# A change to a kernel

A Trainium2 kernel in raw Bass for eight cores. Each change is traced through the code before it is run; then its result is given, and at the end why.

## The inputs

From the reference program:

~~~python
kernel_name = 'mk_sandwich_d1_jaxref_2048_db4f90'
def setup_inputs(seed: int = 0):
    np.random.seed(seed)
    _w = jnp.asarray
    def _L0_attn_setup():
        import jax, jax.numpy as jnp
        import numpy as np
        N_HEADS = 32
        N_KV_HEADS = 8
        ROPE_THETA = 10000.0
        def _rope(x):
            B, S, H, D = x.shape
            inv_freq = 1.0 / ROPE_THETA ** (jnp.arange(0, D, 2, dtype=jnp.float32) / D)
            ang = jnp.arange(S, dtype=jnp.float32)[:, None] * inv_freq[None, :]
            cos = jnp.cos(ang)[None, :, None, :].astype(x.dtype)
            sin = jnp.sin(ang)[None, :, None, :].astype(x.dtype)
            x1 = x[..., 0::2]
            x2 = x[..., 1::2]
            r1 = x1 * cos - x2 * sin
            r2 = x1 * sin + x2 * cos
            return jnp.stack([r1, r2], axis=-1).reshape(B, S, H, D)
        key = jax.random.key(seed)
        ks = jax.random.split(key, 5)
        dim, kv_dim = (2048, 512)
        B, S = (2, 1024)
        s = 0.02
        return {'x': jax.random.normal(ks[0], (B, S, dim), dtype=jnp.float32), 'wq': jax.random.normal(ks[1], (dim, dim), dtype=jnp.float32) * s, 'wk': jax.random.normal(ks[2], (dim, kv_dim), dtype=jnp.float32) * s, 'wv': jax.random.normal(ks[3], (dim, kv_dim), dtype=jnp.float32) * s, 'wo': jax.random.normal(ks[4], (dim, dim), dtype=jnp.float32) * s}
    _L0_attn_in = _L0_attn_setup()
    def _L0_ffn_setup():
        import jax, jax.numpy as jnp
        import numpy as np
        @jax.custom_vjp
        def ste_sign(x):
            return jnp.sign(x)
        def _ste_fwd(x):
            return (jnp.sign(x), None)
        def _ste_bwd(_, g):
            return (g,)
        ste_sign.defvjp(_ste_fwd, _ste_bwd)
        D_MODEL = 2048
        D_HIDDEN = 8192
        key = jax.random.key(seed)
        k_x, k_up, k_dn = jax.random.split(key, 3)
        x = jax.random.normal(k_x, (2, 2048, D_MODEL), dtype=jnp.float32)
        up_weight = jax.random.normal(k_up, (D_HIDDEN, D_MODEL), dtype=jnp.float32) * 0.02
        down_weight = jax.random.normal(k_dn, (D_MODEL, D_HIDDEN), dtype=jnp.float32) * 0.02
        up_scale = jnp.ones((D_HIDDEN,), dtype=jnp.float32)
        down_scale = jnp.ones((D_MODEL,), dtype=jnp.float32)
        output_scale = jnp.ones((1,), dtype=jnp.float32)
        return {'x': x, 'up_weight': up_weight, 'down_weight': down_weight, 'up_scale': up_scale, 'down_scale': down_scale, 'output_scale': output_scale}
    _L0_ffn_in = _L0_ffn_setup()
    _d = {
        "L0_attn_x": _L0_attn_in["x"],
        "L0_attn_wq": _L0_attn_in["wq"],
        "L0_attn_wk": _L0_attn_in["wk"],
        "L0_attn_wv": _L0_attn_in["wv"],
        "L0_attn_wo": _L0_attn_in["wo"],
        "L0_ffn_up_weight": _L0_ffn_in["up_weight"],
        "L0_ffn_down_weight": _L0_ffn_in["down_weight"],
        "L0_ffn_up_scale": _L0_ffn_in["up_scale"],
        "L0_ffn_down_scale": _L0_ffn_in["down_scale"],
        "L0_ffn_output_scale": _L0_ffn_in["output_scale"],
    }
    _x0 = _d["L0_attn_x"]
    _d["L0_attn_x"] = jax.random.normal(jax.random.fold_in(jax.random.key(seed), 1), (2, 4096, 2048), dtype=_x0.dtype)
    del _x0
    return _d
~~~

## The kernel

This version passes the check below. Parts that the changes do not touch are left out, as marked.

~~~python
import numpy as np
from contextlib import ExitStack
import concourse.bass as bass
import concourse.mybir as mybir
from concourse.bass_utils import run_bass_kernel_spmd
F32 = mybir.dt.float32
BF16 = mybir.dt.bfloat16
AF = mybir.ActivationFunctionType
ALU = mybir.AluOpType
ENGINES = ("sync", "gpsimd", "tensor", "vector", "scalar")
KB = 1024
NT = 32
class Prog:
# ... lines 14 to 21 left out
    def sem(self, name):
        self.sems[name] = self.stack.enter_context(self.nc.semaphore(name))
        self.cnt[name] = 0
    def do(self, eng, fn, sig=None, inc=1):
# ... lines 26 to 31 left out
    def wait(self, eng, *toks):
        for tok in toks:
            if tok is None:
                continue
            sig, val = tok
            if val <= 0 or self.seen[eng].get(sig, 0) >= val:
                continue
            self.seen[eng][sig] = val
            self.buf[eng].append(("wait", sig, val))
    def now(self, sig):
        return (sig, self.cnt[sig])
    def v(self, fn):
        return self.do("vector", fn, "v")
    def s(self, fn):
        return self.do("scalar", fn, "s")
    def mm(self, out, lhsT, rhs, start, stop, sig=False):
        return self.do("tensor", lambda e: e.matmul(out, lhsT, rhs, start=start, stop=stop),
                       "t" if sig else None)
    def tr(self, out, in_, ident, sig=False):
        return self.do("tensor", lambda e: e.transpose(out, in_, ident), "t" if sig else None)
    def dma(self, eng, out, in_, sig):
        return self.do(eng, lambda e: e.dma_start(out=out, in_=in_), sig, 16)
    def flush(self):
        for eng in ENGINES:
# ... lines 56 to 68 left out
            {"sync": self.block.sync, "gpsimd": self.block.gpsimd, "tensor": self.block.tensor,
             "vector": self.block.vector, "scalar": self.block.scalar}[eng](body)
def build_nc():
# ... lines 72 to 79 stand in the diff
    ups = nc.dram_tensor("ups", [128, 64], F32, kind="ExternalInput")
    dns = nc.dram_tensor("dns", [1, 2048], F32, kind="ExternalInput")
    outsc = nc.dram_tensor("outsc", [1, 1], F32, kind="ExternalInput")
    csn = nc.dram_tensor("csn", [4096, 96], F32, kind="ExternalInput")
# ... lines 84 to 89 stand in the diff
    stack = ExitStack()
    with stack, nc.Block() as block:
        p = Prog(nc, block, stack)
# ... lines 93 to 99 stand in the diff
        epsb = at("epsb", 0.5, 1, F32)
        ebias = at("ebias", 0.5625, 1, F32)
        outs_sb = at("outs_sb", 0.625, 1, F32)
# ... lines 103 to 143 stand in the diff
        hid = [at("hida", Z + 48, 16 * 512, BF16), at("hidb", Z + 80, 16 * 512, BF16)]
        dacc = at("dacc", Z + 112, 8 * 2048, F32)
        sf_sb = at("sf_sb", Z + 176, 2048, F32)
        xr_lo = [at(f"xr_lo{i}", Z + kb, 2048, F32) for i, kb in enumerate((32, 40, 96, 104))]
        bst8 = at("bst8", 1.0625, 8 * 24, F32)
# ... lines 149 to 163 stand in the diff
            if t >= NT:
# ... lines 165 to 189 stand in the diff
        def ln_scalars(b, t_st):
            p.wait("vector", *t_st)
# ... lines 192 to 204 left out
        def front(t):
            if t >= NT:
                return
            b = t % 2
            p.wait("vector", t_x[t], bst_free[b])
            t_st = [p.v(lambda e, k=k: e.bn_stats(bst[b][:, k * 6:k * 6 + 6],
                                                  xb[b][:, k * 512:(k + 1) * 512])) for k in range(4)]
            ln_scalars(b, t_st)
            p.wait("scalar", t_x[t], xn_free[b])
            t_xn[t] = p.s(lambda e: e.activation(xn[b][:], xb[b][:], AF.Identity,
                                                 bias=mv[b][:, 4:5], scale=mv[b][:, 3:4]))
            bst_free[b] = t_xn[t]
# ... lines 217 to 223 stand in the diff
            b = t % 2
            own = t < 8
            toks = []
            for h in range(2):
                p.wait("tensor", t_xn[t], tp_free[h], t_id)
                t_tp = None
                for j in range(8):
                    ic = h * 8 + j
                    t_tp = p.tr(tpP[h][:, j * 128:(j + 1) * 128], xn[b][:, ic * 128:(ic + 1) * 128],
                                id_bf[:], sig=(j == 7))
                xn_free[b] = t_tp
# ... lines 235 to 393 stand in the diff
        ps2 = stack.enter_context(ExitStack())
        sc = [ps2.enter_context(nc.psum_tensor(f"sc{i}", [128, 1024], F32)) for i in range(3)]
# ... lines 396 to 402 stand in the diff
        t_pv = [None] * NS
        pv_free = [None]
        qt_used = {}
        now = [0]
        vec = [0.0]
        def s_mm(s):
            if s >= NS:
                return
            hf, pi, qs, k2 = steps[s]
            pp, j = pi // 4, pi % 4
            if k2 == 0 and qs == 0 and j == 0:
                for t in range(4 * hf, 4 * hf + 4):
# ... lines 415 to 421 stand in the diff
                    t_s[s] = p.mm(sc[s % 3][:, r * 512 + c * 256:r * 512 + c * 256 + 256],
                                  KT[64 * r:64 * r + 64, k0:k0 + 128],
                                  q_[64 * r:64 * r + 64, j * 512 + qs * 256:j * 512 + qs * 256 + 256],
                                  True, True, sig=(c == 1 and r == 1))
            qt_used[hf, pp] = t_s[s]
        def s_exp(s):
            if s >= NS:
                return
            p.wait("scalar", t_s[s], t_eb, t_pv[s - NE] if s >= NE else None)
            t_e[s] = p.s(lambda e: e.activation(ex[s % NE][:], sc[s % 3][:], AF.Exp,
                                                bias=ebias[:], scale=0.125))
        def s_pv(s):
            hf, pi, qs, k2 = steps[s]
            pp = pi // 4
            p.wait("tensor", t_e[s], t_ones, t_ones2)
            if k2 == 0:
# ... lines 438 to 444 stand in the diff
                        pv[:, r * 256:(r + 1) * 256], VT[:, o:o + 128],
                        ex[s % NE][:, r * 512 + c * 256:r * 512 + c * 256 + 256],
# ... lines 447 to 449 left out
        t_ao = {}
        def s_norm(s):
            hf, pi, qs, k2 = steps[s]
# ... lines 453 to 475 stand in the diff
        def load_blk(buf, dst, src, row, waits):
            t_wl[buf] = []
            for k in range(4):
                p.wait("gpsimd", *(waits[k] if waits else ()))
# ... lines 480 to 485 stand in the diff
            for ic in range(16):
# ... lines 487 to 519 stand in the diff
        xF_free = [None]
        yF_free = [None, None]
        bF_free = [None, None]
        xn2F_free = [None]
        t_x2T = [None] * 8
        t_n = [None] * 4
        def o_acc(t, q, grab):
# ... lines 527 to 529 left out
            p.wait("tensor", f_free[0])
            tk = None
            for ic in range(16):
                p.wait("tensor", t_wl["wf"][ic // 4], t_ao[0, ic])
                tk = p.mm(fP[:], aoT[0][:, ic * 512 + t * 128: ic * 512 + t * 128 + 128],
# ... lines 535 to 541 stand in the diff
            p.v(lambda e: e.tensor_copy(yF[b][:, q * 512:(q + 1) * 512], fP[:]))
            f_free[0] = p.v(lambda e: e.bn_stats(bst[b][:, q * 6:q * 6 + 6], fP[:]))
            yield from until(vec_busy(1.45))
        def o_scalars(b):
            p.wait("vector", p.now("v"))
# ... lines 547 to 552 left out
            yield
            p.wait("vector", t_nm)
        def o_norm(t):
# ... lines 556 to 562 stand in the diff
            t_y = p.v(lambda e: e.tensor_scalar(y[:], y[:], mv[b][:, 3:4], mv[b][:, 4:5], ALU.mult, ALU.add))
            vec_busy(1.4)
# ... lines 565 to 580 left out
            vec_busy(2.8)
# ... lines 582 to 588 stand in the diff
            yield from until(vec_busy(1.5))
            t_n[t] = t_
        def o_turn(t):
            if t_n[t] is None or t_x2T[t] is not None:
                return
            for h in range(2):
                p.wait("tensor", t_n[t], f_free[0])
                t_tp = None
# ... lines 597 to 604 stand in the diff
                    bass.AP(xn2T[0], h * 8 * 512 + t * 128, [[16 * 512, 128], [512, 8], [1, 128]]),
# ... lines 606 to 623 stand in the diff
            load_panels(2, "wp2", [wo_free[0][3][0]])
            for t in (2, 3):
                while t_x2T[t] is None:
# ... lines 627 to 636 stand in the diff
            p.wait("gpsimd", *waits)
            for k in range(4):
                t_wp[q] = p.dma("gpsimd", wo_q[q][:, k * 2048:(k + 1) * 2048],
                                wo[q * 128:(q + 1) * 128, k * 2048:(k + 1) * 2048], sig)
# ... lines 641 to 643 left out
        fill = fills()
        for s in range(3):
            s_mm(s)
        s_exp(0)
# ... lines 648 to 653 stand in the diff
            s_exp(g + 3)
# ... lines 655 to 657 left out
                s_norm(g + 1)
# ... lines 659 to 665 stand in the diff
        ps3 = stack.enter_context(ExitStack())
        woP = [ps3.enter_context(nc.psum_tensor(f"woP{i}", [128, 2048], F32)) for i in range(2)]
        wo_free2 = [t_e[NS - 1], p.now("v")]
        xres_free = [None, None]
        t_xn2 = [None] * 8
# ... lines 671 to 679 left out
        def stage_w(n, k, sl, eng="sync"):
            src, row = (upw, (n // 8) * 4 + n % 8) if n % 8 < 4 else (dnw, (n // 8) * 4 + n % 8 - 4)
            p.wait(eng, stg_free[sl])
# ... lines 683 to 698 left out
        def wo_mm(t):
# ... lines 700 to 703 left out
            def one(q, ic):
                p.wait("tensor", *(t_wl["wf"] if q == 0 else [t_wp[q]]))
                p.wait("tensor", t_ao[1, ic])
# ... lines 707 to 721 left out
        def wo_ln(t):
# ... lines 723 to 747 left out
            p.wait("sync", t_xn2[t])
        def wo_turn(t):
            b = t % 2
            wT = woP[b].ap().bitcast(BF16)
            p.wait("tensor", t_xn2[t])
            for h in range(2):
                o = 2048 + h * 1024
                t_tp = None
                for j in range(8):
                    ic = h * 8 + j
                    t_tp = p.tr(wT[:, o + j * 128:o + (j + 1) * 128], xn2[b][:, ic * 128:(ic + 1) * 128],
                                id_bf[:], sig=(j == 7))
                xn2_free[b] = t_tp
                p.wait("vector", t_tp)
# ... lines 762 to 766 left out
        p.wait("scalar", *att)
# ... lines 768 to 775 stand in the diff
        sign_w(0, 0, 0)
# ... lines 777 to 792 left out
        o_done = t_w[7][3]
# ... lines 794 to 797 left out
        t_da = {}
# ... lines 799 to 805 stand in the diff
        def up(n, hcl, s_):
            U = (n // 8) % 2
            hc = (n % 8) * 4 + hcl
            a = hc % 2
            tk = None
            p.wait("tensor", acc_free[U, a * 2 + s_])
            for ic in range(16):
                p.wait("tensor", t_sign[n, ic // 4])
                tk = p.mm(half[U][:, a * 1024 + s_ * 512: a * 1024 + (s_ + 1) * 512],
# ... lines 815 to 818 left out
            p.wait("vector", tk, t_ups, hid_free[s_])
# ... lines 820 to 884 left out
        p.wait("tensor", *t_x2T[0:4])
# ... lines 886 to 888 left out
        p.wait("sync", t_x2T[7])
# ... lines 890 to 894 left out
        p.wait("tensor", *t_x2T[4:8])
# ... lines 896 to 899 left out
        for qt in range(4):
            U = qt % 2
# ... lines 902 to 953 left out
        p.wait("sync", p.now("so"))
# ... lines 955 to 957 left out
    order = []
    for pp in range(4):
# ... lines 960 to 962 left out
def _tables(qc):
# ... lines 964 to 966 left out
    csn = np.zeros((4096, 96), np.float32)
# ... lines 968 to 971 left out
def make_in_maps(L0_attn_x, L0_attn_wq, L0_attn_wk, L0_attn_wv, L0_attn_wo,
# ... lines 973 to 975 left out
    def rows(w):
        return np.ascontiguousarray(np.asarray(w).reshape(16, 128, 512).transpose(1, 0, 2)).reshape(128, 8192)
    wq_h = np.asarray(L0_attn_wq).reshape(2048, 32, 64)[:, heads].reshape(16, 128, 4, 512)
# ... lines 979 to 985 stand in the diff
        np.asarray(L0_ffn_down_weight).reshape(4, 512, 4, 16, 128).transpose(2, 0, 4, 3, 1)).reshape(2048, 8192)
    ups = np.ascontiguousarray(np.asarray(L0_ffn_up_scale).reshape(64, 128).T)
    in_maps = []
    for c in range(8):
# ... lines 990 to 996 stand in the diff
            "csn": _tables(qc),
            "ident": np.eye(128, dtype=np.float32),
# ... lines 999 to 1009 left out
~~~

## The check

Each version is built for the chip and then run in the instruction-level simulator with its race detector on. The run must end, and the outputs must be finite and agree with the reference within bounds. A version can fail by a data race, a semaphore race, a deadlock, NaN or inf, wrong values, a read of memory that it has not written, or a refusal by the build. The simulator fills memory that was never written with NaN and refuses most reads of bytes that still belong to an earlier tile.

## Change 1, to the kernel above

~~~diff
--- before.py
+++ after.py
@@ -72,8 +72,7 @@
     nc = bass.Bass("TRN2", target_bir_lowering=False)
     x = nc.dram_tensor("x", [4096, 2048], F32, kind="ExternalInput")
     wq = nc.dram_tensor("wq", [4 * 128, 8192], F32, kind="ExternalInput")
-    wk = nc.dram_tensor("wk", [128, 8192], F32, kind="ExternalInput")
-    wv = nc.dram_tensor("wv", [128, 8192], F32, kind="ExternalInput")
+    wkv = nc.dram_tensor("wkv", [2 * 128, 8192], F32, kind="ExternalInput")
     wo = nc.dram_tensor("wo", [4 * 128, 8192], F32, kind="ExternalInput")
     upw = nc.dram_tensor("upw", [2048, 8192], F32, kind="ExternalInput")
     dnw = nc.dram_tensor("dnw", [2048, 8192], F32, kind="ExternalInput")
@@ -84,6 +83,7 @@
     ident = nc.dram_tensor("ident", [128, 128], F32, kind="ExternalInput")
     out = nc.dram_tensor("out", [1024, 2048], F32, kind="ExternalOutput")
     xr2sp = nc.dram_tensor("xr2sp", [1024, 2048], F32, kind="Internal")
+    xsp = nc.dram_tensor("xsp", [24 * 128, 2048], BF16, kind="Internal")
     base = ((nc.sbuf_base + 63) // 64) * 64
     def at(name, kb, cols, dt, parts=128):
         return nc.alloc_sbuf_tensor_at(name, [parts, cols], dt, offset=base + int(kb * KB))
@@ -93,7 +93,7 @@
         for s in ("t", "v", "s", "x0", "x1", "cs0", "cs1", "cs2", "cs3", "cso", "c0", "c1", "g", "idl", "wql",
                   "wa0", "wa1", "wa2", "wa3", "wb0", "wb1", "wb2", "wb3", "wf0", "wf1", "wf2", "wf3",
                   "wp1", "wp2", "wp3", "sg0", "sg1", "sg2", "sg3",
-                  "xr0", "xr1", "xr2", "xr3", "sp0", "sp1", "sp2", "so"):
+                  "xr0", "xr1", "xr2", "xr3", "sp0", "sp1", "sp2", "so", "xs0", "xs1", "xs2", "rl0", "rl1"):
             p.sem(s)
         id_bf = at("id_bf", 0, 128, BF16)
         ups_sb = at("ups_sb", 0.25, 64, F32)
@@ -103,41 +103,43 @@
         bst = [at(f"bst{i}", 0.6875 + 0.125 * i, 24, F32) for i in range(2)]
         mv = [at(f"mv{i}", 0.9375 + 0.0625 * i, 8, F32) for i in range(2)]
         cs_own = at("cs_own", 1.0625, 8 * 96, F32)
-        kqF = at("kqF", 4.0625, 512, BF16)
-        Z = 5.125
+        Z = 4.125
         KT = at("KT", Z, 4 * 4096, BF16)
-        VT = at("VT", Z + 32, 32 * 768, BF16)
+        VT = at("VT", Z + 32, 4 * 32 * 192, BF16)
         xnT_own = at("xnT_own", Z + 80, 16 * 1024, BF16)
         aoT = [at(f"aoT{i}", Z + 128 + 16 * i, 16 * 512, BF16) for i in range(2)]
-        QTa = [at(f"QTa{i}", Z + 160 + 4 * i, 4 * 512, BF16) for i in range(2)]
-        QTb = [at(f"QTb{i}", Z + 168 + 4 * i, 4 * 512, BF16) for i in range(4)]
-        wstg = [at(f"wstg{i}", Z + 48 + 8 * i, 2048, F32) for i in range(4)]
-        wq0_sb = at("wq0_sb", Z + 64, 16 * 512, BF16)
-        wk_sb = at("wk_sb", Z + 112, 16 * 512, BF16)
-        wv_sb = at("wv_sb", Z + 128, 16 * 512, BF16)
-        xb = [at(f"xb{i}", Z + 144 + 8 * i, 2048, F32) for i in range(2)]
-        xn = [at(f"xn{i}", Z + 172 + 4 * i, 2048, BF16) for i in range(2)]
-        xnT_rg = [at(f"xnT_rg{i}", Z + 180 + 4 * i, 2048, BF16) for i in range(2)]
-        rpS = [at(f"rpS{i}", Z + 188 + 2 * i, 512, F32) for i in range(2)]
-        kqS = [at(f"kqS{i}", Z + 192 + i, 512, BF16) for i in range(4)]
-        cs_rg = [at(f"cs_rg{i}", Z + 196 + 0.375 * i, 96, F32) for i in range(4)]
+        QT = [[at(f"QT{h}{i}", Z + 160 + 8 * h + 4 * i, 4 * 512, BF16) for i in range(2)] for h in range(2)]
+        wstg = [at(f"wstg{i}", Z + kb, 2048, F32) for i, kb in enumerate((56, 64, 72, 184))]
+        wkv0 = at("wkv0", Z + 112, 16 * 512, BF16)
+        wq0 = [at(f"wq0_{i}", Z + 128 + 16 * i, 16 * 512, BF16) for i in range(2)]
+        xb = [at(f"xb{i}", Z + 16 + 8 * i, 2048, F32) for i in range(2)]
+        xn = [at(f"xn{i}", Z + 176 + 4 * i, 2048, BF16) for i in range(2)]
+        xnT_rg = [at(f"xnT_rg{i}", Z + 56 + 4 * i, 2048, BF16) for i in range(3)]
+        rpS = [at(f"rpS{i}", Z + 192 + 2 * i, 512, F32) for i in range(2)]
+        kS = [at(f"kS{i}", Z + 196 + 0.5 * i, 256, BF16) for i in range(2)]
+        qS = [at(f"qS{i}", Z + 197 + i, 512, BF16) for i in range(2)]
+        cs_rg = [at(f"cs_rg{i}", Z + 199 + 0.375 * i, 96, F32) for i in range(4)]
         wqA = at("wqA", Z + 112, 16 * 512, BF16)
-        wqB = at("wqB", Z + 144, 16 * 512, BF16)
+        W2 = at("W2", Z + 176, 16 * 512, BF16)
+        xnT_rl = [at(f"xnT_rl{i}", Z + 136 + 4 * i, 2048, BF16) for i in range(2)]
+        rpF = [at(f"rpF{i}", Z + 152 + 2 * i, 512, F32) for i in range(2)]
+        kqF = at("kqF", Z + 156, 512, BF16)
+        kF = [at(f"kF{i}", Z + 157 + 0.5 * i, 256, BF16) for i in range(2)]
+        cs_f = [at(f"cs_f{i}", Z + 158 + 0.375 * i, 96, F32) for i in range(2)]
         NE = 4
-        ex = [at(f"ex{i}", Z + 184 + 2 * i, 1024, BF16) for i in range(NE)]
-        nsA = at("nsA", Z + 192, 512, F32)
-        den = at("den", Z + 196, 256, F32)
-        rpF = [at(f"rpF{i}", Z + 198 + 2 * i, 512, F32) for i in range(2)]
+        ex = [at(f"ex{i}", Z + 192 + 2 * i, 1024, BF16) for i in range(NE)]
+        nsA = at("nsA", Z + 200, 512, F32)
+        den = at("den", Z + 202, 256, F32)
         wo0 = at("wo0", Z + 80, 16 * 512, BF16)
         xn2T = [at("xn2Ta", Z + 96, 16 * 512, BF16), at("xn2Tb", Z + 32, 16 * 512, BF16)]
         yF = [at(f"yF{i}", Z + 112 + 8 * i, 2048, F32) for i in range(2)]
-        xresF = at("xresF", 1.0625, 1024, F32)
-        xn2F = at("xn2F", Z + 198, 2048, BF16)
+        xn2F = at("xn2F", Z + 160, 2048, BF16)
+        xresF = at("xresF", Z + 164, 1024, F32)
         wo_q = [wo0, at("wo1", Z + 112, 16 * 512, BF16), at("wo2", Z + 128, 16 * 512, BF16),
-                at("wo3", Z + 160, 16 * 512, BF16)]
+                at("wo3", Z + 176, 16 * 512, BF16)]
         yb = [at(f"yb{i}", Z + 8 * i, 2048, F32) for i in range(2)]
-        xres = [at(f"xres{i}", Z + 184 + 8 * i, 2048, F32) for i in range(2)]
-        xn2 = [at(f"xn2_{i}", Z + 176 + 4 * i, 2048, BF16) for i in range(2)]
+        xres = [at("xres0", Z + 160, 2048, F32), at("xres1", Z + 192, 2048, F32)]
+        xn2 = [at(f"xn2_{i}", Z + 168 + 4 * i, 2048, BF16) for i in range(2)]
         pan = [at("pan0", Z + 16, 16 * 512, BF16), at("pan1", Z, 16 * 512, BF16)]
         stg_kb = [64, 72, 184, 192]
         stg = [at(f"stg{i}", Z + stg_kb[i], 2048, F32) for i in range(4)]
@@ -149,15 +151,15 @@
         mv8 = at("mv8", 2.0, 8 * 8, F32)
         ps0 = stack.enter_context(ExitStack())
         tpP = [ps0.enter_context(nc.psum_tensor(f"tpP{i}", [128, 1024], BF16)) for i in range(2)]
-        kP = [ps0.enter_context(nc.psum_tensor(f"kP{i}", [128, 512], F32)) for i in range(2)]
-        vP = [ps0.enter_context(nc.psum_tensor(f"vP{i}", [128, 512], F32)) for i in range(2)]
-        qP = ps0.enter_context(nc.psum_tensor("qP", [128, 512], F32))
+        kvP = [ps0.enter_context(nc.psum_tensor(f"kvP{i}", [128, 512], F32)) for i in range(2)]
+        qP = [ps0.enter_context(nc.psum_tensor(f"qP{i}", [128, 512], F32)) for i in range(2)]
         ktP = ps0.enter_context(nc.psum_tensor("ktP", [128, 512], BF16))
+        qtP = ps0.enter_context(nc.psum_tensor("qtP", [128, 512], BF16))
         t_eb = p.v(lambda e: e.memset(ebias[:], -20.0))
         t_eps = p.v(lambda e: e.memset(epsb[:], 1e-5))
         t_id = p.dma("gpsimd", id_bf[:], ident[:], "idl")
         t_ones = p.do("gpsimd", lambda e: e.memset(
-            bass.AP(VT, 64, [[32 * 768, 128], [192, 40], [1, 64]]), 1.0), "g")
+            bass.AP(VT, 64, [[32 * 768, 128], [192, 64], [1, 64]]), 1.0), "g")
         t_x = [None] * NT
         xb_free = [None, None]
         def load_x(t):
@@ -165,25 +167,21 @@
                 return
             p.wait("sync", xb_free[t % 2])
             t_x[t] = p.dma("sync", xb[t % 2][:], x[t * 128:(t + 1) * 128, :], "x%d" % (t % 2))
-        stg_use = [None] * 4
-        def load_w(src, k):
-            p.wait("sync", stg_use[k])
-            return p.dma("sync", wstg[k][:], src[:, k * 2048:(k + 1) * 2048], "sg%d" % k)
-        def cast_w(dst, k, t_l):
-            eng = "vector" if k % 2 == 0 else "scalar"
+        def load_w(k):
+            return p.dma("sync", wstg[k][:], wkv[0:128, k * 2048:(k + 1) * 2048], "sg%d" % k)
+        def cast_w(k, t_l, eng):
             p.wait(eng, t_l)
-            if k % 2 == 0:
-                tok = p.v(lambda e: e.tensor_copy(dst[:, k * 2048:(k + 1) * 2048], wstg[k][:]))
-            else:
-                tok = p.s(lambda e: e.copy(dst[:, k * 2048:(k + 1) * 2048], wstg[k][:]))
-            stg_use[k] = tok
-            return tok
+            d = wkv0[:, k * 2048:(k + 1) * 2048]
+            if eng == "scalar":
+                return p.s(lambda e: e.copy(d, wstg[k][:]))
+            return p.v(lambda e: e.tensor_copy(d, wstg[k][:]))
         load_x(0)
         t_cso = p.dma("scalar", cs_own[:].rearrange("p (t c) -> p t c", c=96),
                       csn.ap()[0:1024, :].rearrange("(t p) c -> p t c", p=128), "cso")
         t_ups = p.dma("scalar", ups_sb[:], ups[:], "c0")
-        l_wk = [load_w(wk, k) for k in range(4)]
+        l_w = [load_w(k) for k in range(2)]
         load_x(1)
+        l_w += [load_w(k) for k in range(2, 4)]
         bst_free = [None, None]
         t_xn = [None] * NT
         xn_free = [None, None]
@@ -217,7 +215,8 @@
             xb_free[b] = t_xn[t]
         tp_free = [None, None]
         t_ev = [None] * NT
-        rg_free = [None, None]
+        rg_free = [None] * 3
+        t_xs = [None] * NT
         def turn(t):
             if t >= NT:
                 return
@@ -235,159 +234,149 @@
                 if own:
                     dst = bass.AP(xnT_own, h * 8 * 1024 + t * 128, [[16 * 1024, 128], [1024, 8], [1, 128]])
                 else:
-                    dst = xnT_rg[b][:, h * 1024:(h + 1) * 1024].rearrange("p (i c) -> p i c", c=128)
-                p.wait("scalar", t_tp, None if own else rg_free[b])
+                    dst = xnT_rg[t % 3][:, h * 1024:(h + 1) * 1024].rearrange("p (i c) -> p i c", c=128)
+                p.wait("scalar", t_tp)
+                if not own:
+                    p.wait("scalar", rg_free[t % 3], t_xs[t - 3], *t_w0)
                 tp_free[h] = p.s(lambda e, h=h, dst=dst: e.copy(
                     dst, tpP[h][:].rearrange("p (i c) -> p i c", c=128)))
                 toks.append(tp_free[h])
             t_ev[t] = toks
+        def spill(t):
+            if 8 <= t < NT:
+                p.wait("sync", *t_ev[t])
+                t_xs[t] = p.dma("sync", xsp[(t - 8) * 128:(t - 7) * 128, :], xnT_rg[t % 3][:], "xs%d" % (t % 3))
         cs_free = [None] * 4
         rp_free = [None]
-        kq_free = [None] * 4
-        kqF_free = [None]
-        def rope(src, cs, cso, dst, dst_free, rp, t_src, t_cs):
+        def rope(src, n, cs, cso, dst, dst_free, rp, t_src, t_cs):
             row = cs.shape[1]
-            cosA = bass.AP(cs, cso, [[row, 128], [0, 8], [1, 32], [0, 2]])
-            sinA = bass.AP(cs, cso + 32, [[row, 128], [0, 8], [2, 32], [1, 2]])
-            swap = bass.AP(src, 1, [[512, 128], [64, 8], [2, 32], [-1, 2]])
+            h = n // 64
+            cosA = bass.AP(cs, cso, [[row, 128], [0, h], [1, 32], [0, 2]])
+            sinA = bass.AP(cs, cso + 32, [[row, 128], [0, h], [2, 32], [1, 2]])
+            col = src[1]
+            swap = bass.AP(src[0], col + 1, [[512, 128], [64, h], [2, 32], [-1, 2]])
             p.wait("vector", t_src, t_cs, rp_free[0])
-            p.v(lambda e: e.tensor_tensor(rp[0][:].rearrange("p (h f q) -> p h f q", h=8, q=2),
-                                          src[:].rearrange("p (h f q) -> p h f q", h=8, q=2), cosA, ALU.mult))
-            t_b = p.v(lambda e: e.tensor_tensor(rp[1][:].rearrange("p (h f q) -> p h f q", h=8, q=2),
+            p.v(lambda e: e.tensor_tensor(rp[0][:, 0:n].rearrange("p (h f q) -> p h f q", h=h, q=2),
+                                          src[0][:, col:col + n].rearrange("p (h f q) -> p h f q", h=h, q=2),
+                                          cosA, ALU.mult))
+            t_b = p.v(lambda e: e.tensor_tensor(rp[1][:, 0:n].rearrange("p (h f q) -> p h f q", h=h, q=2),
                                                 swap, sinA, ALU.mult))
             p.wait("vector", t_b, dst_free)
-            rp_free[0] = p.v(lambda e: e.tensor_add(dst[:], rp[0][:], rp[1][:]))
+            rp_free[0] = p.v(lambda e: e.tensor_add(dst[:, 0:n], rp[0][:, 0:n], rp[1][:, 0:n]))
             return t_b, rp_free[0]
-        t_k = [None] * NT
-        t_v = [None] * NT
+        def flip(src, n, dst, t_src, pool, pool_free):
+            p.wait("tensor", t_src, pool_free)
+            t_f = None
+            for j in range(n // 128):
+                t_f = p.tr(pool[:, j * 128:(j + 1) * 128], src[:, j * 128:(j + 1) * 128], id_bf[:],
+                           sig=(j == n // 128 - 1))
+            p.wait("vector", t_f)
+            return t_f, p.v(lambda e: e.tensor_copy(dst, pool[:, 0:n].rearrange("p (j c) -> p j c", c=128)))
+        def kt_dst(blk, t):
+            return bass.AP(KT, blk * 8192 + t * 128, [[4 * 4096, 128], [4096, 2], [1, 128]])
+        def vt_dst(blk, t):
+            return bass.AP(VT, blk * 12288 + t * 192, [[32 * 768, 128], [6144, 2], [128, 2], [1, 64]])
+        def qt_dst(b, t):
+            return bass.AP(QT[t // 4][b % 2], (t % 4) * 128, [[4 * 512, 128], [512, 4], [1, 128]])
+        t_kv = [None] * NT
         t_rk = [None] * NT
-        k_free = [None, None]
-        v_free = [None, None]
+        kv_free = [[None, None], [None, None]]
+        kS_free = [None, None]
         kt_free = [None]
         t_csr = [None] * NT
+        t_kt = [None, None]
+        t_vt = [None, None]
         def xnT_of(t, ic):
             if t < 8:
                 return xnT_own[:, ic * 1024 + t * 128: ic * 1024 + t * 128 + 128]
-            return xnT_rg[t % 2][:, ic * 128:(ic + 1) * 128]
-        def k_mm(t):
+            return xnT_rg[t % 3][:, ic * 128:(ic + 1) * 128]
+        def kv_mm(t):
             b = t % 2
-            p.wait("tensor", k_free[b])
+            p.wait("tensor", *kv_free[b])
             for ic in range(16):
-                p.wait("tensor", t_ev[t][ic // 8], t_wk[ic // 4])
-                t_k[t] = p.mm(kP[b][:], xnT_of(t, ic), wk_sb[:, ic * 512:(ic + 1) * 512],
-                              ic == 0, ic == 15, sig=(ic == 15))
-        def v_mm(t):
+                p.wait("tensor", t_ev[t][ic // 8], t_w0[ic // 4])
+                t_kv[t] = p.mm(kvP[b][:], xnT_of(t, ic), wkv0[:, ic * 512:(ic + 1) * 512],
+                               ic == 0, ic == 15, sig=(ic == 15))
+            rg_free[t % 3] = t_kv[t]
+        def kv_out(t):
             b = t % 2
-            p.wait("tensor", v_free[b])
-            for ic in range(16):
-                p.wait("tensor", t_wv[ic // 4])
-                t_v[t] = p.mm(vP[b][:], xnT_of(t, ic), wv_sb[:, ic * 512:(ic + 1) * 512],
-                              ic == 0, ic == 15, sig=(ic == 15))
-            rg_free[b] = t_v[t]
-        def v_ev(t):
-            b = t % 2
-            p.wait("scalar", t_v[t])
-            if t >= 10:
-                p.wait("scalar", *stg_use)
-            if t >= 21:
-                p.wait("scalar", t_q0[7])
-            v_free[b] = p.s(lambda e: e.copy(
-                bass.AP(VT, t * 768, [[32 * 768, 128], [192, 4], [128, 2], [1, 64]]),
-                vP[b][:].rearrange("p (g a c) -> p g a c", g=4, a=2)))
-        def k_rope(t):
             if t < 8:
-                t_b, t_rk[t] = rope(kP[t % 2], cs_own, t * 96, kqS[t % 2], kq_free[t % 2], rpS, t_k[t], t_cso)
+                t_b, t_rk[t] = rope((kvP[b], 0), 256, cs_own, t * 96, kS[b], kS_free[b], rpS, t_kv[t], t_cso)
             else:
-                t_b, t_rk[t] = rope(kP[t % 2], cs_rg[t % 4], 0, kqS[t % 2], kq_free[t % 2], rpS, t_k[t], t_csr[t])
+                t_b, t_rk[t] = rope((kvP[b], 0), 256, cs_rg[t % 4], 0, kS[b], kS_free[b], rpS, t_kv[t], t_csr[t])
                 cs_free[t % 4] = t_b
-            k_free[t % 2] = t_b
+            t_vt[0] = p.v(lambda e: e.tensor_copy(
+                vt_dst(0, t), kvP[b][:, 256:512].rearrange("p (g a c) -> p g a c", g=2, a=2)))
+            kv_free[b] = [t_b, t_vt[0]]
         def load_cs(t):
             if t < 8 or t >= NT:
                 return
             p.wait("sync", cs_free[t % 4])
             t_csr[t] = p.dma("sync", cs_rg[t % 4][:], csn[t * 128:(t + 1) * 128, :], "cs%d" % (t % 4))
-        def flip(src, dst_aps, t_src, pool, pool_free):
-            p.wait("tensor", t_src, pool_free)
-            t_f = None
-            for j in range(4):
-                t_f = p.tr(pool[:, j * 128:(j + 1) * 128], src[:, j * 128:(j + 1) * 128], id_bf[:], sig=(j == 3))
-            p.wait("vector", t_f)
-            return t_f, p.v(lambda e: e.tensor_copy(
-                dst_aps, pool[:, 0:512].rearrange("p (j c) -> p j c", c=128)))
         def k_flip(t):
-            kq_free[t % 2], kt_free[0] = flip(
-                kqS[t % 2], bass.AP(KT, t * 128, [[4 * 4096, 128], [4096, 4], [1, 128]]), t_rk[t], ktP, kt_free[0])
-        t_q0 = [None] * 8
-        t_rq0 = [None] * 8
-        q_free = [None]
+            kS_free[t % 2], kt_free[0] = flip(kS[t % 2], 256, kt_dst(0, t), t_rk[t], ktP, kt_free[0])
+            t_kt[0] = kt_free[0]
+        t_q0 = [None] * 16
+        t_rq0 = [None] * 16
+        q_free = [None, None]
+        qS_free = [None, None]
+        qt_free = [None]
         t_qt = {}
-        def qt_dst(b, t):
-            q_ = QTa[b % 2] if t < 4 else QTb[b]
-            return bass.AP(q_, (t % 4) * 128, [[4 * 512, 128], [512, 4], [1, 128]])
-        def q0_mm(t):
-            p.wait("tensor", t_wq0, q_free[0])
+        def q0_mm(i):
+            b, t = i // 8, i % 8
+            p.wait("tensor", t_wq0[b], q_free[i % 2])
             for ic in range(16):
-                t_q0[t] = p.mm(qP[:], xnT_own[:, ic * 1024 + t * 128: ic * 1024 + t * 128 + 128],
-                               wq0_sb[:, ic * 512:(ic + 1) * 512], ic == 0, ic == 15, sig=(ic == 15))
-        def q0_rope(t):
-            q_free[0], t_rq0[t] = rope(qP, cs_own, t * 96, kqS[2 + t % 2], kq_free[2 + t % 2], rpS, t_q0[t], t_cso)
-        def q0_flip(t):
-            kq_free[2 + t % 2], kt_free[0] = flip(kqS[2 + t % 2], qt_dst(0, t), t_rq0[t], ktP, kt_free[0])
-            t_qt[0, t] = kt_free[0]
+                t_q0[i] = p.mm(qP[i % 2][:], xnT_own[:, ic * 1024 + t * 128: ic * 1024 + t * 128 + 128],
+                               wq0[b][:, ic * 512:(ic + 1) * 512], ic == 0, ic == 15, sig=(ic == 15))
+        def q0_rope(i):
+            q_free[i % 2], t_rq0[i] = rope((qP[i % 2], 0), 512, cs_own, (i % 8) * 96, qS[i % 2], qS_free[i % 2],
+                                           rpS, t_q0[i], t_cso)
+        def q0_flip(i):
+            qS_free[i % 2], qt_free[0] = flip(qS[i % 2], 512, qt_dst(i // 8, i % 8), t_rq0[i], qtP, qt_free[0])
+            t_qt[i // 8, i % 8] = qt_free[0]
+        for t in range(8, 12):
+            load_cs(t)
+        t_wq0 = []
+        for b in range(2):
+            for k in range(4):
+                tok = p.dma("gpsimd", wq0[b][:, k * 2048:(k + 1) * 2048],
+                            wq[b * 128:(b + 1) * 128, k * 2048:(k + 1) * 2048], "wql")
+            t_wq0.append(tok)
+            if b == 0:
+                p.wait("gpsimd", tok)
         front(0)
-        t_wk = [cast_w(wk_sb, k, l_wk[k]) for k in range(4)]
+        load_x(2)
         turn(0)
-        load_x(2)
-        l_wv = [load_w(wv, k) for k in range(4)]
+        t_w0 = [cast_w(k, l_w[k], ("vector", "scalar")[k % 2]) for k in range(4)]
         front(1)
         load_x(3)
-        for t in range(8, 12):
-            load_cs(t)
-        k_mm(0)
-        turn(1)
-        k_rope(0)
-        front(2)
-        k_mm(1)
-        k_flip(0)
-        turn(2)
-        k_rope(1)
-        k_mm(2)
-        k_flip(1)
-        t_wv = [cast_w(wv_sb, k, l_wv[k]) for k in range(4)]
-        k_rope(2)
-        load_x(4)
-        front(3)
-        turn(3)
-        for t in range(2):
-            v_mm(t)
-            v_ev(t)
-        load_x(5)
-        p.wait("gpsimd", *stg_use)
-        for k in range(4):
-            t_wq0 = p.dma("gpsimd", wq0_sb[:, k * 2048:(k + 1) * 2048], wq[0:128, k * 2048:(k + 1) * 2048], "wql")
-        for t in range(2, NT):
+        qi = 0
+        for t in range(NT):
             front(t + 2)
             load_x(t + 4)
-            if t >= 3:
+            if t == 0:
+                kv_mm(0)
+                turn(1)
+            else:
                 turn(t + 1)
-                k_mm(t)
-            if t >= 3:
+                kv_mm(t)
+            spill(t + 1)
+            if t >= 1:
                 k_flip(t - 1)
-            if 9 <= t < 17:
-                q0_flip(t - 9)
-            v_mm(t)
-            if t >= 3:
-                k_rope(t)
-            if t >= 8:
-                load_cs(t + 4)
-            v_ev(t)
-            if 8 <= t < 16:
-                q0_mm(t - 8)
-                q0_rope(t - 8)
+            if qi >= 1:
+                q0_flip(qi - 1)
+            kv_out(t)
+            load_cs(t + 4 if t >= 8 else 0)
+            if t >= 8 and qi < 16 and t % 3 != 2:
+                q0_mm(qi)
+                q0_rope(qi)
+                qi += 1
         k_flip(NT - 1)
-        p.wait("gpsimd", t_q0[7])
+        if qi == 16 and (1, 7) not in t_qt:
+            q0_flip(15)
+        p.wait("gpsimd", p.now("s"), p.now("t"), p.now("xs0"), p.now("xs1"), p.now("xs2"))
         t_ones2 = p.do("gpsimd", lambda e: e.memset(
-            bass.AP(VT, 40 * 192 + 64, [[32 * 768, 128], [192, 88], [1, 64]]), 1.0), "g")
+            bass.AP(VT, 64 * 192 + 64, [[32 * 768, 128], [192, 64], [1, 64]]), 1.0), "g")
         stage1 = (p.now("v"), p.now("s"), p.now("t"))
         p.wait("tensor", *stage1)
         ps0.close()
@@ -396,7 +385,8 @@
         pv = ps2.enter_context(nc.psum_tensor("pv", [128, 512], F32))
         fP = ps2.enter_context(nc.psum_tensor("fP", [128, 512], F32))
         fT = fP.ap().bitcast(BF16)
-        steps = [(hf, pi, qs, k2) for hf in range(2) for pi in range(16) for qs in range(2) for k2 in range(16)]
+        steps = [(hf, pi, qs, k2) for blk in range(2) for hf in range(2) for pi in range(8 * blk, 8 * blk + 8)
+                 for qs in range(2) for k2 in range(16)]
         NS = len(steps)
         t_s = [None] * NS
         t_e = [None] * NS
@@ -415,7 +405,8 @@
                     p.wait("tensor", t_qt[pp, t])
             if s >= 3:
                 p.wait("tensor", t_e[s - 3])
-            q_ = QTa[pp % 2] if hf == 0 else QTb[pp]
+                p.wait("tensor", t_kt[pp // 2], t_vt[pp // 2])
+            q_ = QT[hf][pp % 2]
             for c in range(2):
                 for r in range(2):
                     k0 = pp * 4096 + (2 * k2 + c) * 128
@@ -438,7 +429,7 @@
                 p.wait("tensor", pv_free[0])
             for c in range(2):
                 for r in range(2):
-                    o = (2 * k2 + c) * 768 + pp * 192 + 64 * r
+                    o = pp * 6144 + (2 * k2 + c) * 192 + 64 * r
                     first = k2 == 0 and c == 0
                     last = k2 == 15 and c == 1
                     t_pv[s] = p.do("tensor", lambda e, o=o, r=r, c=c, first=first, last=last: e.matmul(
@@ -453,23 +444,33 @@
             p.wait("vector", t_pv[s], ns_free[0])
             t_a = p.v(lambda e: e.tensor_copy(nsA[:], pv[:]))
             pv_free[0] = t_a
+            vec_busy(0.8)
+            behind.append(s_divide(t_a, hf, pi, qs))
+        def s_divide(t_a, hf, pi, qs):
+            yield
             p.wait("vector", t_a)
             p.v(lambda e: e.tensor_copy(den[0:64, :], nsA[64:128, 0:256]))
             t_d = p.v(lambda e: e.tensor_copy(den[64:128, :], nsA[0:64, 256:512]))
+            vec_busy(0.7)
+            yield
             p.wait("vector", t_d)
             t_r = p.v(lambda e: e.reciprocal(den[:], den[:]))
+            vec_busy(1.8)
+            yield
+            yield
             p.wait("vector", t_r)
             lo = pi * 512 + qs * 256
             p.v(lambda e: e.tensor_tensor(aoT[hf][0:64, lo:lo + 256], nsA[0:64, 0:256], den[0:64, :], ALU.mult))
             ns_free[0] = p.v(lambda e: e.tensor_tensor(
                 aoT[hf][64:128, lo:lo + 256], nsA[64:128, 256:512], den[64:128, :], ALU.mult))
             t_ao[hf, pi] = ns_free[0]
-            vec[0] = max(vec[0], now[0]) + 4.2
+            vec_busy(0.8)
+        behind = []
         def vec_busy(us):
-            vec[0] = max(vec[0], now[0] + 0.5) + us
+            vec[0] = max(vec[0], now[0] + 0.3) + us
             return vec[0]
         def until(at_):
-            while now[0] < at_ + 0.7:
+            while now[0] < at_ + 0.2:
                 yield
         f_free = [None]
         t_wl = {}
@@ -480,6 +481,9 @@
                 t_wl[buf].append(p.dma("gpsimd", dst[:, k * 2048:(k + 1) * 2048],
                                        src[row * 128:(row + 1) * 128, k * 2048:(k + 1) * 2048],
                                        "%s%d" % (buf, k)))
+        kqF_free = [None]
+        kF_free = [None, None]
+        cf_free = [None, None]
         def q_tile(b, t, buf, w_sb):
             p.wait("tensor", f_free[0])
             tk = None
@@ -487,33 +491,85 @@
                 p.wait("tensor", t_wl[buf][ic // 4])
                 tk = p.mm(fP[:], xnT_own[:, ic * 1024 + t * 128: ic * 1024 + t * 128 + 128],
                           w_sb[:, ic * 512:(ic + 1) * 512], ic == 0, ic == 15, sig=(ic == 15))
-                yield
-            t_b, t_r = rope(fP, cs_own, t * 96, kqF, kqF_free[0], rpF, tk, t_cso)
+                yield 1
+            t_b, t_r = rope((fP, 0), 512, cs_own, t * 96, kqF, kqF_free[0], rpF, tk, t_cso)
             yield from until(vec_busy(2.1))
-            if t < 4 and b >= 2:
-                yield from until(128 * (b - 1))
-                p.wait("vector", qt_used[0, b - 2])
-            kqF_free[0], f_free[0] = flip(kqF, qt_dst(b, t), t_r, fT, t_b)
+            yield from until(256 * (t // 4) + 128 * (b - 1))
+            p.wait("vector", qt_used[t // 4, b - 2])
+            kqF_free[0], f_free[0] = flip(kqF, 512, qt_dst(b, t), t_r, fT, t_b)
             t_qt[b, t] = f_free[0]
+            print('q',b,t,now[0],end='; ')
             yield from until(vec_busy(0.5))
             return tk
+        def kv_fill():
+            rl_free = [None, None]
+            t_rl = [None] * NT
+            t_cf = [None] * NT
+            s1 = (p.now("t"), p.now("v"), p.now("s"))
+            def reload_cs(t):
+                if t >= NT:
+                    return
+                p.wait("sync", *s1)
+                p.wait("sync", cf_free[t % 2])
+                t_cf[t] = p.dma("sync", cs_f[t % 2][:], csn[t * 128:(t + 1) * 128, :], "cs%d" % (t % 2))
+            def reload(t):
+                if t < NT:
+                    p.wait("sync", rl_free[t % 2], t_xs[t])
+                    t_rl[t] = p.dma("sync", xnT_rl[t % 2][:], xsp[(t - 8) * 128:(t - 7) * 128, :],
+                                    "rl%d" % (t % 2))
+            p.wait("vector", *[p.now("xs%d" % k) for k in range(3)])
+            load_blk("wb", W2, wkv, 1, [s1] * 4)
+            load_blk("wa", wqA, wq, 2, [s1] * 4)
+            reload_cs(0)
+            reload_cs(1)
+            reload(8)
+            reload(9)
+            yield from until(12)
+            def turn_k(t):
+                kF_free[t % 2], f_free[0] = flip(kF[t % 2], 256, kt_dst(1, t), t_r[t], fT, f_free[0])
+                t_kt[1] = f_free[0]
+                vec_busy(0.4)
+            t_r = [None] * NT
+            for t in range(NT):
+                a = t % 2
+                p.wait("tensor", f_free[0], t_rl[t])
+                tk = None
+                for ic in range(16):
+                    p.wait("tensor", t_wl["wb"][ic // 4])
+                    lhs = (xnT_own[:, ic * 1024 + t * 128: ic * 1024 + t * 128 + 128] if t < 8
+                           else xnT_rl[a][:, ic * 128:(ic + 1) * 128])
+                    tk = p.mm(fP[:], lhs, W2[:, ic * 512:(ic + 1) * 512], ic == 0, ic == 15, sig=(ic == 15))
+                    yield 1
+                if t >= 8:
+                    rl_free[a] = tk
+                cf_free[a], t_r[t] = rope((fP, 0), 256, cs_f[a], 0, kF[a], kF_free[a], rpF, tk, t_cf[t])
+                t_vt[1] = f_free[0] = p.v(lambda e, t=t: e.tensor_copy(
+                    vt_dst(1, t), fP[:, 256:512].rearrange("p (g a c) -> p g a c", g=2, a=2)))
+                reload_cs(t + 2)
+                if t + 2 >= 10:
+                    reload(t + 2)
+                yield from until(vec_busy(1.7))
+                if t >= 1:
+                    turn_k(t - 1)
+                    yield from until(vec[0])
+            turn_k(NT - 1)
+            yield from until(vec[0])
+            kv_done[0] = tk
+            print('kv end',now[0])
+        kv_done = [None]
         def q_fill():
-            s1 = [(p.now("t"), p.now("v"), p.now("s"))] * 4
-            load_blk("wa", wqA, wq, 1, s1)
-            load_blk("wb", wqB, wq, 2, s1)
-            yield from until(16)
-            for t in range(0, 4):
-                tk = yield from q_tile(1, t, "wa", wqA)
-            load_blk("wa", wqA, wq, 3, [(tk,)] * 4)
-            for t in (4, 0, 1, 2, 3, 5, 6):
-                yield from q_tile(2, t, "wb", wqB)
+            yield from kv_fill()
+            load_blk("wb", W2, wq, 3, [(kv_done[0],)] * 4)
             for t in range(0, 8):
-                tk = yield from q_tile(3, t, "wa", wqA)
-            load_blk("wa", wqA, wq, 1, [(tk,)] * 4)
-            yield from q_tile(2, 7, "wb", wqB)
-            for t in range(4, 8):
-                tk = yield from q_tile(1, t, "wa", wqA)
+                yield from q_tile(2, t, "wa", wqA)
+            for t in range(0, 8):
+                tk = yield from q_tile(3, t, "wb", W2)
             wo_free[0] = [(tk,)] * 4
+            load_blk("wf", wo0, wo, 0, wo_free[0])
+            load_panels(3, "wp3", [tk])
+            t_qdone[0] = p.now("v")
+            yield from until(768)
+        t_qdone = [None]
         wo_free = [None]
         t_x2 = [None] * 8
         t_sp = [None] * 8
@@ -535,7 +591,7 @@
                           wo0[:, ic * 512:(ic + 1) * 512], ic == 0, ic == 15, sig=(ic == 15 or (grab and ic % 4 == 3)))
                 if grab and ic % 4 == 3:
                     wo_free[0][ic // 4] = (tk,)
-                yield
+                yield 1
             while t >= 2 and t_n[t - 2] is None:
                 yield
             p.wait("vector", tk, yF_free[b], bF_free[b], t_sp[t - 2] if t >= 2 else None)
@@ -556,7 +612,7 @@
             b = t % 2
             y = yF[b]
             def load_xh(c):
-                p.wait("sync", xF_free[0], t_xn[NT - 1], t_qt[1, 7])
+                p.wait("sync", xF_free[0], t_xn[NT - 1], qt_used[0, 3])
                 return p.dma("sync", xresF[:], x[t * 128:(t + 1) * 128, c * 1024:(c + 1) * 1024], "x0")
             t_xr = load_xh(0)
             yield from o_scalars(b)
@@ -582,7 +638,7 @@
             yield from o_scalars(b)
             while t >= 1 and t_x2T[t - 1] is None:
                 yield
-            p.wait("vector", xn2F_free[0])
+            p.wait("vector", xn2F_free[0], qt_used[0, 2])
             t_ = p.v(lambda e: e.tensor_scalar(xn2F[:], y[:], mv[b][:, 3:4], mv[b][:, 4:5], ALU.mult, ALU.add))
             bF_free[b] = t_
             yF_free[b] = t_
@@ -597,8 +653,8 @@
                 for j in range(8):
                     t_tp = p.tr(fT[:, j * 128:(j + 1) * 128], xn2F[:, (h * 8 + j) * 128:(h * 8 + j + 1) * 128],
                                 id_bf[:], sig=(j == 7))
-                    if j == 3:
-                        yield
+                    if j % 4 == 3:
+                        yield 1
                 xn2F_free[0] = t_tp
                 p.wait("vector", t_tp)
                 f_free[0] = p.v(lambda e, h=h: e.tensor_copy(
@@ -606,18 +662,16 @@
                     fT[:, 0:1024].rearrange("p (i c) -> p i c", c=128)))
                 yield from until(vec_busy(1.0))
             t_x2T[t] = f_free[0]
-        behind = []
+            print('x2T',t,now[0],end='; ')
         def o_fill():
             for a in (0, 2):
                 for q in range(4):
-                    load_blk("wf", wo0, wo, q, wo_free[0])
-                    if a == 2 and q == 2:
-                        load_panels(3, "wp3", [qt_used[1, 1]])
-                    if a == 0 and q == 0:
-                        yield from until(now[0] + 14)
+                    if a or q:
+                        load_blk("wf", wo0, wo, q, wo_free[0])
                     wo_free[0] = [None] * 4
                     for t in (a, a + 1):
                         yield from o_acc(t, q, t == a + 1)
+                        print("acc",t,q,now[0])
                         if q == 3:
                             behind.append(o_norm(t))
             load_blk("wf", wo0, wo, 0, wo_free[0])
@@ -627,10 +681,16 @@
                     yield
                     yield from o_turn(t)
             load_panels(1, "wp1", [t_n[2], t_n[3], t_sp[2], t_sp[3]])
+        credit = [0.0]
         def step():
-            next(fill, None)
+            credit[0] = min(credit[0] + 1.75, 2.5)
+            while credit[0] > 0:
+                c = next(fill, None)
+                if c is None:
+                    break
+                credit[0] -= c
             for g in list(behind):
-                if next(g, 1):
+                if next(g, 1) == 1:
                     behind.remove(g)
         t_wp = [None] * 4
         def load_panels(q, sig, waits):
@@ -648,6 +708,9 @@
         s_exp(1)
         for g in range(0, NS, 2):
             now[0] = g
+            while g + 4 >= NS // 2 and kv_done[0] is None:
+                now[0] += 1
+                step()
             s_mm(g + 3)
             s_mm(g + 4)
             s_exp(g + 2)
@@ -659,7 +722,7 @@
             step()
             now[0] = g + 1
             step()
-        while t_x2T[3] is None:
+        while t_x2T[3] is None or behind:
             now[0] += 1
             step()
         ps2.close()
@@ -768,8 +831,9 @@
         p.wait("vector", *att)
         stage_w(0, 0, 0)
         stage_w(0, 1, 1)
+        p.wait("sync", t_x2T[3], xF_free[0])
         load_res(4)
-        p.wait("sync", t_ao[1, 15], xn2F_free[0])
+        p.wait("sync", t_ao[1, 15])
         load_res(5)
         wo_mm(4)
         wo_ln(4)
@@ -799,7 +863,7 @@
         t_bn = {}
         xr_tok = {}
         hid_free = [None, None]
-        p.wait("sync", t_sp[6], t_sp[7], t_xn2[6], t_xn2[7])
+        p.wait("sync", o_done, t_sp[6], t_sp[7], t_xn2[6], t_xn2[7])
         p.wait("scalar", t_x2[6], t_x2[7])
         load_panel(1)
         t_outs = p.dma("sync", outs_sb[:], bass.AP(outsc, 0, [[0, 128], [1, 1]]), "c1")
@@ -979,7 +1043,9 @@
     wq_h = np.ascontiguousarray(wq_h.transpose(2, 1, 0, 3)).reshape(512, 8192)
     wo_h = np.asarray(L0_attn_wo).reshape(32, 64, 2048)[heads].reshape(16, 128, 4, 512)
     wo_h = np.ascontiguousarray(wo_h.transpose(2, 1, 0, 3)).reshape(512, 8192)
-    wk_h, wv_h = rows(L0_attn_wk), rows(L0_attn_wv)
+    wkv_h = np.concatenate([rows(np.concatenate([np.asarray(L0_attn_wk)[:, 256 * h:256 * h + 256],
+                                                 np.asarray(L0_attn_wv)[:, 256 * h:256 * h + 256]], axis=1))
+                            for h in range(2)])
     upl = np.ascontiguousarray(
         np.asarray(L0_ffn_up_weight).reshape(16, 512, 16, 128).transpose(0, 3, 2, 1)).reshape(2048, 8192)
     dnl = np.ascontiguousarray(
@@ -990,7 +1056,7 @@
         b, qc = c // 4, c % 4
         in_maps.append({
             "x": np.ascontiguousarray(np.roll(np.asarray(L0_attn_x[b]), -qc * 1024, axis=0)),
-            "wq": wq_h, "wk": wk_h, "wv": wv_h, "wo": wo_h,
+            "wq": wq_h, "wkv": wkv_h, "wo": wo_h,
             "upw": upl, "dnw": dnl, "ups": ups,
             "dns": np.asarray(L0_ffn_down_scale).reshape(1, 2048),
             "outsc": np.asarray(L0_ffn_output_scale).reshape(1, 1),
~~~

### Trace

1. The diff in order.
   - Inputs: `wk`/`wv` become `wkv` [256, 8192]. DRAM `xsp` [3072, 2048] bf16 is added, with semaphores xs0-2 and rl0-1.
   - SBUF map: Z goes from 5.125 to 4.125. QT, `wkv0`, `wq0[2]`, `xb`, three `xnT_rg`, `W2`, `xnT_rl`, `rpF`, `kF`, `cs_f`, `ex`, `xresF`, `xn2F`, `wo3`, `xres` and `xn2` move or appear.
   - PSUM stage 1: kvP×2, qP×2, ktP, qtP, tpP×2.
   - Stage 1: only K/V half 0 and Q blocks 0, 1 are made. `xnT_rg` is spilled.
   - Attention: order is block, then half. K/V half 1 and Q 2, 3 are fill work.
   - `s_norm` is split into a deferred `s_divide`. `step` gets credits.
   - Tail: new waits before `load_res(4)`, and `o_done` before staging. The host packs `wkv`.

2. Space. The old end was 5.125+202 = 207.125 KiB (`rpF`, `xn2F`). The new end is `den`: 4.125+202+1 = 207.125 KiB, equal. `cs_own` ends at 1.0625+3 = 4.0625, below Z. Closed.

3. Layout. KT half 1 starts at element 8192, Z+16, exactly under `xb`. `kt_dst(0, t)` reaches only Z..Z+16. VT half 1 starts at 12288 elements, Z+56, under `xnT_rg` (56..68) and wstg0-2. The reader `pp * 6144 + (2*k2+c)*192 + 64*r` matches `vt_dst` (192 t, 6144 per pair, 128 per head). The partition row 32·768 = 24576 = 4·32·192. `wkv` row block h holds K columns 256h.. and V columns 256h.., so pairs 2h and 2h+1. Values agree.

4. Stage 1 first trips. `xnT_rg[2]` at t=8 waits `*t_w0`, so the casts have left wstg0/1. At t=11 it waits `rg_free[2]` = t_kv[8] and t_xs[8]. `spill(t)` waits both halves of `t_ev[t]`. Each xs semaphore has one DMA in flight, since the slot's next write waited for it.

5. Does `q0_flip(qi - 1)` repeat? Q tiles come at t = 9,10,12,13,...,30,31, sixteen in all. At t=11 qi=2 flips 1, and at t=12 it flips 1 again. `qS[1]` is rewritten only by rope(3), recorded at t=13, which waits the newer `qS_free[1]`. The same bytes go to QT, and the second copy follows the first through `qt_free`, so the repeat is harmless. At t=31 tile 14 is flipped; `q0_flip(15)` follows the loop.

6. PSUM. tpP, kvP and qP take six banks; ktP and qtP are 1 KiB each. If both lay in one bank, the vector copy of ktP could meet the transposes into qtP, as `flip` waits only on its own pool. The Trainium skill (PSUM page) makes such a pair a collision whatever the columns. Whether raw `psum_tensor` packs two half banks is not shown by the printed lines; eight banks suffice if each takes one. This stays a risk, not a finding.

7. `t_ones2` covers Z+56..80. It waits `p.now("s")`, `p.now("t")` and all xs. The vector casts of wstg0/2 are ordered through the tensor's `t_w0` wait. Vector writes of VT half 1 come after `p.wait("vector", *[p.now("xs%d" % k) ...])`, and their matmuls follow `stage1`, which also ends the `xb` reads. The memset and the V copies touch disjoint bytes.

8. `kv_fill` loads. `W2` (176..192) lies over `xn` and wstg3, `wqA` over `wkv0`; each chunk waits `s1` = t, v, s. `reload_cs` puts `s1` on sync before any reload. `xnT_rl` (136..144) lies over `wq0[0]`, finished by then. `reload` waits `t_xs[t]`, so the DRAM bytes have landed, as the DMA page requires of a dependent DMA. `rl_free` is the matmul that waited `t_rl`. cs0/cs1 are reused after `s1`, one DMA at a time.

9. fP. After tile t, rope reads columns 0..255, the V copy reads 256..511 and becomes `f_free`, and `turn_k(t-1)` waits `f_free` before writing fT. `kF[a]` waits the transposes of t-2. Tile t+1 waits the flip copy. Closed.

10. Does the fill finish before step 512? `s_mm(512)`, recorded at g=508, indexes `t_qt[2, 0..3]`; a missing key would stop the build. From stored credit 2.5, matmuls per step run 3,2,1,2,2,2,1,2,1, so rope lands at T+8. `vec_busy(1.7)` gives 10.0, resuming at T+11; `turn_k` then resumes at T+12. A tile takes 12 steps. 32 tiles from 12 end near 397.

11. Collisions with norms: at g the vector clock gets 0.8, then 0.7, 1.8, 0.8 over four steps. A rope at g makes the clock 2.8, 3.5, 5.3, so `turn_k` ends at g+6 instead of g+4. At about two extra steps per tile at worst, K/V ends near 460. Four Q tiles of 12 steps make about 508 in that extreme, but a 12-step tile does not meet the 16-step norm at that phase every time; nearer one extra step gives about 430, and Q near 480. It closes with a modest margin.

12. Later keys: `t_qt[3, 0..3]` by 640, `t_qt[2, 4..7]` by 768 and `t_qt[3, 4..7]` by 896. Sixteen Q tiles end near 620-640, with b=3, t<4 near 580. The last four wait `until(512)`. QT reuse: `until(128)` for (0,0), 384 for (1,0), 256 for (0,1), 512 for (1,1) match the ends of those uses, and `qt_used` is waited. Closed.

13. Overlays with aoT. `aoT[0]` pi 8..15 is 136..144, over `xnT_rl`; it is written only after step 512. The guard `while g + 4 >= NS // 2 and kv_done[0] is None` and the rope's wait on `tk` close it. `aoT[1]` pi 8..15 is 152..160, over `rpF`, `kqF`, `kF`, `cs_f`; those norms begin after 768, when Q tiles are finished and the vector waited their transposes.

14. `s_divide`. Its last part is recorded four steps after its norm, before the next norm at sixteen, so `ns_free` is current. `o_acc` resumes near 769 and asks for `t_ao[0, 15]` about eight steps later; the last divide is recorded near 770. The final `or behind` drains the rest. `o_turn` now yields before setting `xn2F_free`, but `o_norm` holds on `t_x2T[t-1] is None`. Closed.

15. Tail overlays. `xresF` (164) waits `qt_used[0, 3]`; `xn2F` (160) waits `qt_used[0, 2]`. `xres0` waits `t_x2T[3], xF_free[0]`; `xres1` over ex waits `t_ao[1, 15]`, behind the last PV. `wo3` waits the last Q matmul on W2. stg2 (184) now meets `wo3`, and `o_done` is added on sync. First uses of `sf_sb` and dacc are in left-out lines.

16. Deadlock. Every wait names a token already recorded, so no cycle can form among them.

17. Weighing. No certain fault was met. The risks are the half-bank pair of step 6, the margin of step 11 and the left-out tail. The riskiest new access is the attention write over `xnT_rl`, closed by the `kv_done` guard and the vector's wait on `tk`. The forecast is a pass.

Verdict before the run: it passes the check (chance of passing: 72 in 100).

### Result

The version failed with a data race.

~~~text
RaceCondition: Single-core race (core 0)
WRITE(xresF_110) without proper synchronization with prior op WRITE(xresF_110) that updates x0 to 288, but this WRITE only waited on x0 >= 272. Both are SDMA packets (numbered per (queue, engine) ring, over the whole run, in the order their producers registered them): prior is packets on HWDGE queue of SP (qSPDynamicHW) engines 0,1,2,3,4,5,6,7,8,9,10,11,12,13,14,15 (#141 on engine 0); current is packets on HWDGE queue of SP (qSPDynamicHW) engines 0,1,2,3,4,5,6,7,8,9,10,11,12,13,14,15 (#142 on engine 0): same ring (engine 0), but no packet from #141 up to (not including) #142 carries DMB or WB, [cut]
Prior Instruction I-458 :  SP DMACopy out=[dt.float32@xresF_110_set:[[1024, 128], [1, 1024]]] in=[dt.float32@x_set+1024:[[2048, 128], [1, 1024]]] queue=qSPDynamicHW mode=Copy oob_is_err=True cce_op=AluOpType.bypass single_packet=False ant_dge_precooked=True  update:S[x0]+=16
Current Instruction I-459 :  SP DMACopy out=[dt.float32@xresF_110_set:[[1024, 128], [1, 1024]]] in=[dt.float32@x_set+262144:[[2048, 128], [1, 1024]]] queue=qSPDynamicHW mode=Copy oob_is_err=True cce_op=AluOpType.bypass single_packet=False ant_dge_precooked=True  update:S[x0]+=16
~~~

## Trying a fix

The message, cut after its DMB/WB clause, shows two writes of the single `xresF`. I-458 reads x+1024, tile 0's second half, and raises x0 to 288. I-459 reads x+262144 = 128·2048, tile 1's first half, and waited only x0 >= 272. Stage 1 left x0 at 16·16 = 256, so 272 is tile 0's first half. `o_norm(1)` therefore took `xF_free[0]` before `o_norm(0)` recorded its second read (likely in left-out lines). The `credit` lines set it off: `o_acc`, formerly one matmul per step, now gets 1.75, so the tiles' `o_norm` generators in `behind` overlap. One repair is to keep the next tile's first `load_xh` unrecorded until both halves are consumed. Holding at `load_xh(0)` covers every tile and keeps the credits; `xn2F` already has such a hold.

~~~diff
--- before.py
+++ after.py
@@ -575,4 +575,5 @@
         t_sp = [None] * 8
         xF_free = [None]
+        xF_turn = [0]
         yF_free = [None, None]
         bF_free = [None, None]
@@ -615,4 +616,6 @@
                 p.wait("sync", xF_free[0], t_xn[NT - 1], qt_used[0, 3])
                 return p.dma("sync", xresF[:], x[t * 128:(t + 1) * 128, c * 1024:(c + 1) * 1024], "x0")
+            while xF_turn[0] < t:
+                yield
             t_xr = load_xh(0)
             yield from o_scalars(b)
@@ -636,4 +639,5 @@
                 p.v(lambda e, k=k: e.bn_stats(bst[b][:, k * 6:k * 6 + 6], y[:, k * 512:(k + 1) * 512]))
             vec_busy(2.8)
+            xF_turn[0] = t + 1
             yield from o_scalars(b)
             while t >= 1 and t_x2T[t - 1] is None:
~~~

Tile t's first load is now recorded only after tile t-1 has passed both residual halves, so `xF_free[0]` should be the vector read that waited x0 >= 288. No circular hold arises: `o_norm(t)` already needs `t_x2T[t - 1]`, which follows that point. Space and semaphore counts stay. The risks are a later `t_n[1]` meeting a left-out `o_turn` call that expects it earlier, and a second race in the unprinted tail. These leave moderate confidence. Chance of passing: 73 in 100.

The patched version passed the check.

The run confirms that holding tile t's first `load_xh` until `xF_turn[0]` reaches t removes the race, and neither feared risk, a stuck `o_turn` or a second race in the tail, appeared. The patched version was not run on a chip. The marker's place rests on left-out lines. It cures the fault. It also gives up the overlap of that load, and of the `o_scalars` and first normalisation that stand after it in `o_norm`, with the earlier tile's residual halves. The credits stay.

## Why change 1 failed

The deciding rule is that a new load of a single buffer must be ordered after the earlier load and after the last read of what that load brought. The token in `xF_free[0]` gives both only once that last read has been recorded. The Trainium skill's DMA page says that one queue does not order two DMAs: within one ring a later write is not ordered after an earlier write.

What protected these lines for tiles 0 and 1 before the change was pace alone. Sixteen matmuls of `o_acc` took at least sixteen steps, so the earlier `o_norm` had passed its second half before the next one recorded its first load. The reads stand in left-out lines, so this is inferred from the code and from the pass of the version above.

On a chip tile 1's rows can replace half 1 before it is read (not run).

The trace in hindsight. Step 15 closed `xresF` with `qt_used[0, 3]`, which covers only the old QT bytes. It never asked which value `xF_free[0]` holds when a second `o_norm` starts. Step 14 checked concurrent generators for `ns_free` and `xn2F`, and cited the hold on `t_x2T[t-1] is None`; that line stands after `load_xh(0)` and cannot protect it.

The printed code showed the gap: `behind.append(o_norm(t))` runs for `t in (a, a + 1)`, `load_xh(0)` came before any yield, and `o_acc` holds only on `t_n[t - 2]`. Step 10 had already found nine steps for sixteen matmuls. Applied to `o_acc`, with two more steps for `until(vec_busy(1.45))`, this puts the two norms about ten steps apart, or more where the vector clock is busy. Up to the place of the patch's marker `o_norm` has vector estimates of 1.4 and 2.8, one `o_scalars` and two loads. Some of its yields may stand in left-out lines, so the overlap cannot be counted exactly; the gap called for a check of `xF_free`.

Step 16's argument about recorded tokens is also why a stale token can pass unnoticed. Step 6's half-bank pair was reported neither by this run nor by that of the patched version.

To carry over. When a change alters the pace at which generators record instructions, check for each buffer or slot shared by two generators that the free token is read only after the earlier generator has recorded its last use, or that another wait gives the same order.
